# A change to a kernel

A Trainium2 kernel in raw Bass. Each change is traced through the code before it is run; then its result is given, and at the end why.

## The inputs

From the reference program:

~~~python
kernel_name = 'mk_gnn_preln_d4_gnn_r64_9f0d3f'
~~~

The reference program's inputs, by name, type and shape:

~~~text
x: float32 [50000, 128]
src: int32 [25000]
dst: int32 [25000]
edge_attr_16: float32 [25000, 16]
L0_gnn_Ws: float32 [5, 128, 128]
L0_gnn_Wes: float32 [5, 16, 128]
L0_gnn_a_srcs: float32 [5, 128]
L0_gnn_a_dsts: float32 [5, 128]
L0_gnn_a_edges: float32 [5, 128]
L0_gnn_biases: float32 [5, 128]
L0_gnn_mid_ws: float32 [3, 128, 128]
L1_gnn_W: float32 [128, 128]
L1_gnn_b_lin: float32 [128]
L1_gnn_alpha: float32 [1, 4, 64]
L1_gnn_bias: float32 [128]
L2_gnn_nbr_w: float32 [128, 128]
L2_gnn_self_w: float32 [128, 128]
L2_gnn_b: float32 [128]
L3_gnn_Ws0: float32 [128, 256]
L3_gnn_Wn0: float32 [128, 256]
L3_gnn_b0: float32 [256]
L3_gnn_Ws1: float32 [256, 256]
L3_gnn_Wn1: float32 [256, 256]
L3_gnn_b1: float32 [256]
L3_gnn_Ws2: float32 [256, 128]
L3_gnn_Wn2: float32 [256, 128]
L3_gnn_b2: float32 [128]
~~~

## The kernel

This version passes the check below. Parts that the changes do not touch are left out, as marked.

~~~python
import math
from contextlib import ExitStack
import concourse.bass as bass
from concourse import mybir
F32 = mybir.dt.float32
I32 = mybir.dt.int32
U8 = mybir.dt.uint8
ACT = mybir.ActivationFunctionType
ALU = mybir.AluOpType
AX = mybir.AxisListType.X
P = 128
D = 128
MAC = 512
K4 = MAC // P
# ... lines 15 to 45 left out
def edge_rows(t, m):
    v = t.rearrange("(m k p) f -> m p k f", p=P, k=K4)
    return v[m] if isinstance(m, int) else v[bass.ds(m, 1)].rearrange("a p k f -> p (a k) f")
def chunk(t, m, w):
    return t[:, m * w:(m + 1) * w] if isinstance(m, int) else t[:, bass.ds(m * w, w)]
# ... lines 51 to 56 left out
        self.EM = -(-e // MAC)
# ... lines 58 to 60 left out
def pairs(nc_eng, count, body):
    if count // 2 > 0:
        with nc_eng.Fori(0, count // 2) as i:
            body(i * 2, (0, 1))
    if count % 2:
        body(count - 1, (0,))
def prepare_edges(nc, c, src, dst, ea):
    d, S = c.d, Signals(nc, "edges")
    QP, ET, E, NP = d.QP, d.ET, d.E, d.NP
    qf, rem = E // 256, E % 256
    n1 = (E - 1) // 256
    with ExitStack() as st:
        def sb(name, shape, dt=F32):
            return st.enter_context(nc.sbuf_tensor(f"{S.tag}_{name}", shape, dt))
# ... lines 75 to 128 left out
            v.tensor_copy(dR[:], di[:]).then_inc(S("rows"), 1)
# ... lines 130 to 141 left out
            v.tensor_scalar(c.last[:, 255:256], dR[:, 255:256], nf[:], None, ALU.not_equal).then_inc(S("last"), 1)
# ... lines 143 to 188 left out
def prepare_tiles(nc, c):
    d, S = c.d, Signals(nc, "tiles")
    with ExitStack() as st:
        def sb(name, shape, dt=F32):
            return st.enter_context(nc.sbuf_tensor(f"{S.tag}_{name}", shape, dt))
        db = [sb(f"db{i}", [P, MAC]) for i in range(2)]
        sbc = [sb(f"sbc{i}", [P, MAC]) for i in range(2)]
        sf = [sb(f"sf{i}", [P, 2 * MAC], U8) for i in range(2)]
# ... lines 197 to 205 left out
        def _(sp):
            def load(m, pars):
                for b in pars:
                    g = m + b
                    sp.wait_ge(S("bfree"), g + 1)
                    sp.sem_inc(S("sp_pass"), 1)
                    sp.dma_start(db[b][:], bcast(c.dstRow, g)).then_inc(S(f"d_in{b}"), 16)
                    sp.dma_start(sbc[b][:], bcast(c.srcRow, g)).then_inc(S(f"s_in{b}"), 16)
# ... lines 214 to 269 left out
def prepare_weights(nc, c, w):
    d, S = c.d, Signals(nc, "weights")
    QP, EL_ROWS = d.QP, 256
    qf, rem = d.E // 256, d.E % 256
    with ExitStack() as st:
        def sb(name, shape, dt=F32):
            return st.enter_context(nc.sbuf_tensor(f"{S.tag}_{name}", shape, dt))
# ... lines 277 to 413 left out
class Norm:
    def __init__(self, st, nc, S, name, par):
        def sb(n, shape):
            return [st.enter_context(nc.sbuf_tensor(f"{S.tag}_{name}_{n}{i}", shape, F32)) for i in range(par)]
        self.S, self.name = S, name
# ... lines 419 to 421 left out
        S, n = self.S, self.name
# ... lines 423 to 426 left out
        S, n = self.S, self.name
# ... lines 428 to 433 left out
        S, n = self.S, self.name
# ... lines 435 to 437 left out
        S, n = self.S, self.name
# ... lines 439 to 441 left out
        S, n = self.S, self.name
# ... lines 443 to 445 left out
        S, n = self.S, self.name
# ... lines 447 to 456 left out
        S, n = self.S, self.name
# ... lines 458 to 463 left out
        last = pe.transpose(out[:, k * P:(k + 1) * P], src[:, k, :], ident)
# ... lines 465 to 467 left out
        last = pe.transpose(out[:, k, :], src[:, k * P:(k + 1) * P], ident)
# ... lines 469 to 471 left out
        last = pe.matmul(out[:, k, 0:w.shape[1]], hT[:, k * P:(k + 1) * P], w, start=True, stop=True)
    last.then_inc(done, 1)
FLY = 4
# ... lines 475 to 486 left out
def store_rows(sp, S, nm, n, table, g, b, buf, stores, name="st"):
    if isinstance(g, int) and g == nm - 1:
        before = (b - 1) % FLY
        sp.wait_ge(S(f"{name}{before}"), ((g - 1 - before) // FLY) * stores * 16 + 16 * n)
    sp.sem_inc(S("sp_pass"), 1)
# ... lines 492 to 507 left out
class PoolJobs:
    def __init__(self, st, nc, c, S, width=D):
        self.c, self.S = c, S
        def sb(name, shape, dt):
            return [st.enter_context(nc.sbuf_tensor(f"{S.tag}_{name}{j}", shape, dt)) for j in range(c.d.U)]
# ... lines 513 to 519 left out
        S, n = self.S, len(out_in)
        for out, src in out_in:
# ... lines 522 to 533 left out
        c, S, d = self.c, self.S, self.c.d
# ... lines 535 to 543 left out
        c, S = self.c, self.S
# ... lines 545 to 562 left out
        c, S = self.c, self.S
# ... lines 564 to 575 left out
def nodes_gat(nc, c, x):
    d, S = c.d, Signals(nc, "gatn")
    N, NM = d.N, d.NM
    with ExitStack() as st:
        def each(name, shape, dt=F32):
            return [st.enter_context(nc.sbuf_tensor(f"{S.tag}_{name}{i}", shape, dt)) for i in range(FLY)]
# ... lines 582 to 592 left out
        psR = [st.enter_context(nc.psum_tensor(f"{S.tag}_psR{i}", [P, MAC], F32)) for i in range(FLY)]
        psT = [st.enter_context(nc.psum_tensor(f"{S.tag}_psT{i}", [P, MAC], F32)) for i in range(FLY)]
        block = st.enter_context(nc.Block())
        def k4(q):
            return q[:].rearrange("p (k f) -> p k f", k=K4)
# ... lines 598 to 607 left out
        def _(sp):
            def load(gb):
                for g, b in gb:
                    sp.wait_ge(S("xb"), g + 1)
                    sp.sem_inc(S("sp_pass"), 1)
                    sp.dma_start(xin[b][:], node_rows(x, g, N)).then_inc(S(f"x_load{b}"), 16)
# ... lines 614 to 641 left out
        def _(v):
            v.sem_inc(S("xb"), FLY)
            v.sem_inc(S("hp5_used"), FLY)
            def loaded(gb):
                for g, b in gb:
                    v.wait_ge(S(f"x_load{b}"), (g - b) * (16 // FLY) + 16)
# ... lines 648 to 821 left out
class Runs:
    def __init__(self, st, nc, c, S):
        self.c, self.S = c, S
        self.low = st.enter_context(nc.sbuf_tensor(f"{S.tag}_low", [4, c.d.QP + 1], F32))
        self.zero = st.enter_context(nc.sbuf_tensor(f"{S.tag}_zero", [4, c.d.QP + 1], F32))
        self.back = st.enter_context(nc.sbuf_tensor(f"{S.tag}_back", [4, c.d.QP + 1], F32))
# ... lines 828 to 830 left out
        S = self.S
# ... lines 832 to 843 left out
        S, q = self.S, self.c.d.QP
# ... lines 845 to 863 left out
    def tensor(self, pe, name, kind, heads, out):
        S, q, c = self.S, self.c.d.QP, self.c
# ... lines 866 to 870 left out
        carried = ends[0:heads, 1:q + 1] if kind == "spread" else ends[0:heads, 0:q]
        pe.transpose(self.psC[0:q, 0:heads], carried, c.ident[0:heads, 0:heads]).then_inc(S(name + "_carry"), 1)
def edge_degrees(nc, c):
    d, S = c.d, Signals(nc, "degrees")
    q = d.QP
    with ExitStack() as st:
        def sb(name, h=1):
            return st.enter_context(nc.sbuf_tensor(f"{S.tag}_{name}", [P, h, 256], F32))
# ... lines 879 to 912 left out
class Gather:
    def __init__(self, st, nc, c, S, width, dt=F32):
        self.c, self.S, self.U = c, S, c.d.U
        self.ring = [st.enter_context(nc.sbuf_tensor(f"{S.tag}_ring{j}", [P, K4, width], dt)) for j in range(self.U)]
        self.ix = [st.enter_context(nc.sbuf_tensor(f"{S.tag}_ix{j}", [P, K4], I32)) for j in range(self.U)]
    def rows(self, pool, table, idx):
        S, U = self.S, self.U
# ... lines 920 to 937 left out
def rows_of_dst(nc, c, tag, table, target, scores=False):
    d, S = c.d, Signals(nc, tag)
    with ExitStack() as st:
# ... lines 941 to 948 left out
                sp.sem_inc(S("sp_pass"), 1)
# ... lines 950 to 952 left out
        def _(v):
            def use(m, j):
                if scores:
                    v.tensor_copy(chunk(c.SL, m, K4), g.ring[j][:, :, D])
                    v.tensor_copy(chunk(c.SD, m, K4), g.ring[j][:, :, D + 1]).then_inc(S("cols"), 1)
                    v.wait_ge(S("cols"), m + 1)
# ... lines 959 to 968 left out
def gather_sources(nc, c, l):
    d, S = c.d, Signals(nc, f"src{l}")
    H = 4 if l == 5 else 1
    with ExitStack() as st:
# ... lines 973 to 978 left out
        def _(act):
            g.each(act, lambda m, j: act.activation(chunk(c.G, m, MAC).rearrange("p (k f) -> p k f", k=K4),
                                                    g.ring[j][:, :, 0:D], ACT.Copy).then_inc(S("g_copied"), 1))
# ... lines 982 to 991 left out
def attention(nc, c, l):
    d, S = c.d, Signals(nc, f"att{l}")
    H = 4 if l == 5 else 1
    q = d.QP
    with ExitStack() as st:
        def sb(name):
            return st.enter_context(nc.sbuf_tensor(f"{S.tag}_{name}", [P, H, 256], F32))
        s, sf, u, y, z = sb("s"), sb("sf"), sb("u"), sb("y"), sb("z")
# ... lines 1000 to 1008 left out
        def cols(t):
            return t[:, 0:d.ET * H].rearrange("p (t h) -> p t h", h=H)
        @block.tensor
        def _(pe):
# ... lines 1013 to 1022 left out
            for ps, t in ((psS, s), (psD, sf)):
# ... lines 1024 to 1027 left out
                last.then_inc(S("turned_back"), 1)
        @block.scalar
        def _(act):
# ... lines 1031 to 1033 left out
            act.activation(sf[0:q], sf[0:q], ACT.Exp).then_inc(S("exp"), 1)
        @block.vector
        def _(v):
# ... lines 1037 to 1058 left out
            v.tensor_tensor(sf[0:q], sf[0:q], z[0:q], ALU.subtract).then_inc(S("sf_less"), 1)
# ... lines 1060 to 1066 left out
            v.tensor_tensor(sf[0:q], sf[0:q], u[0:q], ALU.mult).then_inc(S("weights"), 1)
            v.wait_ge(S("turned_back"), 2)
# ... lines 1069 to 1073 left out
def pairs_ahead(eng, count, body):
    even = count // 2 * 2
    if even > 2:
        with eng.Fori(0, even // 2 - 1) as i:
            body(i * 2, (0, 1), (0, 1))
    if even:
        body(even - 2, (0, 1), tuple(range(count - even)))
    if count - even:
        body(even, (0,), ())
def gat_messages(nc, c, l):
    d, S = c.d, Signals(nc, f"msg{l}")
    H = 4 if l == 5 else 1
    TW = c.TW[l]
    with ExitStack() as st:
        def two(name, shape, dt=F32):
            return [st.enter_context(nc.sbuf_tensor(f"{S.tag}_{name}{i}", shape, dt)) for i in range(2)]
        def bank(name, shape):
            return [st.enter_context(nc.psum_tensor(f"{S.tag}_{name}{i}", shape, F32)) for i in range(2)]
        same, carried = two("same", [P, MAC], U8), two("carried", [P, MAC], U8)
        hd, s32 = two("hd", [P, K4, TW]), two("s32", [P, MAC])
        gw, hw, agg = two("gw", [P, MAC]), two("hw", [P, MAC]), two("agg", [P, MAC])
# ... lines 1095 to 1097 left out
        rows = two("rows", [P, K4, D + 8])
        ix = two("ix", [P, K4], I32)
        scrap = two("scrap", [P, 1])
        psA, psM, psR = bank("psA", [P, MAC]), bank("psM", [P, MAC]), bank("psR", [P, K4, 256])
# ... lines 1102 to 1106 left out
        def k4(t):
            return t[:].rearrange("p (k f) -> p k f", k=K4)
        def loaded(eng, what, g, b):
            eng.wait_ge(S(f"{what}_in{b}"), (g - b) * 8 + 16)
        @block.sync
        def _(sp):
            def fetch(what, buf, src, free, g, b):
                sp.wait_ge(S(free), g + 1)
                sp.sem_inc(S("sp_pass"), 1)
                sp.dma_start(buf, src).then_inc(S(f"{what}_in{b}"), 16)
            def early(m, pars):
                for b in pars:
                    g = m + b
                    fetch("same", same[b][:], chunk(c.SF, g * 2, MAC), "s32", g, b)
                    fetch("hd", hd[b][:], edge_rows(c.HP[l][d.N:, :], g), "hw", g, b)
            def late(m, pars):
                for b in pars:
                    g = m + b
                    fetch("carried", carried[b][:], chunk(c.SF, g * 2 + 1, MAC), "agg3", g, b)
            def body(m, pars, ahead):
                early(m + 2, ahead)
                for b in pars:
                    g = m + b
                    if 1 <= l <= 3:
                        fetch("extra", extra[b][:], chunk(c.X0T, g, MAC), extra_used, g, b)
                    if l >= 4:
                        fetch("extra", k4(extra[b]), edge_rows(c.XD, g), extra_used, g, b)
                late(m + 2, ahead)
# ... lines 1135 to 1138 left out
        def _(pool):
            def weigh(m, pars):
                for b in pars:
                    g = m + b
                    pool.wait_ge(S("msg"), g + 1)
                    pool.tensor_tensor(gw[b][:].rearrange("p (a f) -> p a f", f=D // H),
                                       chunk(c.G, g, MAC).rearrange("p (a f) -> p a f", f=D // H),
                                       chunk(c.AL, g, K4 * H).unsqueeze(2).broadcast_to([P, K4 * H, D // H]),
                                       ALU.mult).then_inc(S("gw"), 1)
            def body(m, pars, ahead):
                weigh(m + 2, ahead)
                if l == 5:
                    for b in pars:
# ... lines 1152 to 1155 left out
                        pool.tensor_copy(ix[b][:], chunk(c.canonI, g, K4)).then_inc(S("ix"), 1)
# ... lines 1157 to 1162 left out
            if l == 5:
                for b in range(2):
                    pool.dma_start(scrap[b][:], c.ident[:, 0:1]).then_inc(S(f"put{b}"), 16)
# ... lines 1166 to 1171 left out
        def _(v):
            v.sem_inc(S("hw"), 2)
            v.sem_inc(S("agg3"), 1)
# ... lines 1175 to 1178 left out
            v.sem_inc(S("cols"), 2)
            v.memset(agg[1][:, MAC - 1:MAC], 0.0).then_inc(S("agg3"), 1)
            def own_rows(m, pars):
                for b in pars:
                    g = m + b
                    loaded(v, "hd", g, b)
                    v.wait_ge(S("msg"), g + 1)
                    v.tensor_tensor(hw[b][:].rearrange("p (a f) -> p a f", f=D // H),
                                    hd[b][:, :, 0:D].rearrange("p k (h f) -> p k h f", h=H) if H > 1 else hd[b][:, :, 0:D],
                                    chunk(c.AF, g, K4 * H).unsqueeze(2).broadcast_to([P, K4 * H, D // H]),
                                    ALU.mult).then_inc(S("hw"), 1)
            def carry(m, pars):
                for b in pars:
                    g = m + b
                    loaded(v, "carried", g, b)
                    v.wait_ge(S("msg"), g + 3)
                    for k in range(K4):
                        v.wait_ge(S(f"agg{(k - 1) % 4}"), g + (1 if k else 2))
                        before = agg[b][:, k * P - 1:k * P] if k else agg[1 - b][:, MAC - 1:MAC]
                        v.scalar_tensor_tensor(out=agg[b][:, k * P:(k + 1) * P], in0=carried[b][:, k * P:(k + 1) * P],
                                               scalar=before, in1=psA[b][:, k * P:(k + 1) * P],
                                               op0=ALU.mult, op1=ALU.add).then_inc(S(f"agg{k}"), 1)
            def body(m, pars, ahead):
                if l >= 4:
                    own_rows(m + 2, ahead)
                for b in pars:
# ... lines 1205 to 1207 left out
                    if l == 0:
                        v.wait_ge(S("agg3"), g + 3)
                        v.tensor_scalar(hT[b][:], agg[b][:], c.b0col[:], None, ALU.add).then_inc(S("x0"), 1)
                    elif l < 4:
                        v.wait_ge(S("agg3"), g + 3)
                        v.scalar_tensor_tensor(out=mix[b][:], in0=agg[b][:], scalar=1.0 - ALPHA, in1=extra[b][:],
                                               op0=ALU.mult, op1=ALU.add).then_inc(S("mixed"), 1)
                    else:
# ... lines 1216 to 1221 left out
                        v.tensor_tensor(k4(mix[b]), k4(psM[b]), bias[:].unsqueeze(1).broadcast_to([P, K4, D]), ALU.add).then_inc(S("x_bias"), 1)
# ... lines 1223 to 1242 left out
                if l == 4:
                    for b in pars:
# ... lines 1245 to 1247 left out
                        v.tensor_tensor(rows[b][:], psR[b][:, :, 0:D + 8], c.blin[:].unsqueeze(1).broadcast_to([P, K4, D + 8]),
                                        ALU.add).then_inc(S("rows"), 1)
                if l < 5:
                    HN = 4 if l == 4 else 1
                    for b in pars:
                        g = m + b
                        v.wait_ge(S("rows"), g + 1)
                        v.tensor_copy(chunk(c.SL, g, K4 * HN).rearrange("p (k h) -> p k h", h=HN), rows[b][:, :, D:D + HN])
                        v.tensor_copy(chunk(c.SD, g, K4 * HN).rearrange("p (k h) -> p k h", h=HN),
                                      rows[b][:, :, D + HN:D + 2 * HN]).then_inc(S("cols"), 1)
# ... lines 1258 to 1261 left out
        def _(act):
            act.sem_inc(S("s32"), 2)
            for b in range(2):
                for name in (["x0_out"] if l == 0 else ["x_out"] if l == 4 else []) + (["rows_out"] if l < 5 else []):
                    act.dma_start(scrap[b][:], c.ident[:, 0:1]).then_inc(S(f"{name}{b}"), 16)
                    act.wait_ge(S(f"{name}{b}"), 16)
            def widen(m, pars):
                for b in pars:
                    g = m + b
                    loaded(act, "same", g, b)
                    act.wait_ge(S("msg"), g + 1)
                    act.activation(s32[b][:], same[b][:], ACT.Copy).then_inc(S("s32"), 1)
            def body(m, pars, ahead):
                widen(m + 2, ahead)
                if l == 0:
                    for b in pars:
                        g = m + b
                        act.wait_ge(S("x0s"), g + 1)
                        act.dma_start(chunk(c.X0T, g, MAC), mix[b][:]).then_inc(S(f"x0_out{b}"), 16)
# ... lines 1281 to 1285 left out
                if l == 4:
                    for b in pars:
                        g = m + b
                        act.wait_ge(S("x_sum"), g + 3)
                        act.dma_start(edge_rows(c.XD, g), k4(mix[b])).then_inc(S(f"x_out{b}"), 16)
                    for b in pars:
                        ln.root(act, b, m + b)
                    for b in pars:
                        ln.apply(act, b, m + b, k4(z[b]), k4(mix[b]), S("r"))
                    for b in pars:
                        g = m + b
                        act.wait_ge(S("rT_ps"), g + 1)
                        act.activation(hT[b][:], psM[b][:], ACT.Copy).then_inc(S("hT"), 1)
                if l < 4:
                    for b in pars:
                        g = m + b
                        act.wait_ge(S("projected"), g + 3)
                        act.wait_ge(S("cols"), g + 1)
                        act.wait_ge(S(f"rows_out{b}"), (g - b) * 8 + 16)
                        act.activation(rows[b][:, :, 0:NW], psR[b][:, :, 0:NW], ACT.Copy).then_inc(S("rows"), 1)
                if l < 5:
                    for b in pars:
                        g = m + b
                        act.wait_ge(S("rows"), g + 1)
                        act.dma_start(edge_rows(c.HP[l + 1][d.N:, :], g), rows[b][:, :, 0:NW]).then_inc(S(f"rows_out{b}"), 16)
            widen(0, tuple(range(min(2, d.EM))))
            pairs_ahead(act, d.EM, body)
# ... lines 1313 to 1316 left out
        def _(pe):
# ... lines 1318 to 1320 left out
            def sums(m, pars):
                for b in pars:
                    g = m + b
                    pe.wait_ge(S("gw"), g + 1)
                    pe.wait_ge(S("hw"), g + 3)
                    pe.wait_ge(S("s32"), g + 3)
                    pe.wait_ge(S("agg3"), g + 1)
                    for k in range(K4):
                        col = slice(k * P, (k + 1) * P)
                        pe.matmul(psA[b][:, col], gw[b][:, col], s32[b][:, col], start=True, stop=False)
                        last = pe.matmul(psA[b][:, col], hw[b][:, col], c.ident[:], start=False, stop=True)
                    last.then_inc(S("msg"), 1)
            def body(m, pars, ahead):
# ... lines 1334 to 1337 left out
                        pe.matmul(psM[b][:], c.M[:, l - 1, :], mix[b][:], start=True, stop=True).then_inc(S("mid"), 1)
                if l >= 4:
                    for b in pars:
                        g = m + b
                        pe.wait_ge(S("agg3"), g + 3)
                        turn_back(pe, k4(psM[b]), agg[b], c.ident[:], S("turned"))
                sums(m + 2, ahead)
                if l == 4:
                    for b in pars:
                        g = m + b
                        pe.wait_ge(S("r"), g + 1)
                        turn(pe, psM[b], k4(z[b]), c.ident[:], S("rT_ps"))
                if l < 5:
# ... lines 1351 to 1358 stand in the diff
    S.end()
def singly(body):
    return lambda m, pars: [body(m, (b,)) for b in pars]
def sum_by_source(nc, c):
    d, S = c.d, Signals(nc, "bysrc")
    with ExitStack() as st:
        def two(name, shape, dt=F32):
            return [st.enter_context(nc.sbuf_tensor(f"{S.tag}_{name}{i}", shape, dt)) for i in range(2)]
        x, r, rows = two("x", [P, K4, D]), two("r", [P, K4, D]), two("rows", [P, K4, D])
        sbc, same = two("sbc", [P, MAC]), two("same", [P, K4, MAC])
        gix, pix = two("gix", [P, K4], I32), two("pix", [P, K4], I32)
        scrap = st.enter_context(nc.sbuf_tensor(f"{S.tag}_scrap", [P, K4 + 1], F32))
# ... lines 1371 to 1374 left out
        def _(pool):
            def gathers(g, b):
                pool.wait_ge(S("r"), g + 1)
                pool.sem_inc(S("pool_pass"), 1)
                pool.tensor_copy(gix[b][:], chunk(c.idxD, g, K4)).then_inc(S("gix"), 1)
                pool.wait_ge(S("gix"), g + 1)
                pool.sem_inc(S("pool_pass"), 1)
                for k in range(K4):
                    pool.indirect_dma_start(out=x[b][:, k, :], out_offset=None, in_=c.X2,
                                            in_offset=bass.IndirectOffsetOnAxis(ap=gix[b][:, k:k + 1], axis=0)
                                            ).then_inc(S(f"slot{b}"), 16)
            def adds(g, b):
# ... lines 1387 to 1389 left out
                pool.tensor_copy(pix[b][:], chunk(c.accI, g, K4)).then_inc(S("pix"), 1)
                pool.wait_ge(S("pix"), g + 1)
                pool.sem_inc(S("pool_pass"), 1)
                for k in range(K4):
                    pool.indirect_dma_start(out=c.NS, out_offset=bass.IndirectOffsetOnAxis(ap=pix[b][:, k:k + 1], axis=0),
                                            in_=rows[b][:, k, :], in_offset=None, bounds_check=d.NP + MAC - 1,
                                            oob_is_err=True, compute_op=ALU.add).then_inc(S("put"), 16)
            for k in range(K4 + 1):
                pool.dma_start(scrap[:, k:k + 1], c.ident[:, 0:1]).then_inc(S("put"), 16)
            for g in range(min(2, d.EM)):
                gathers(g, g)
            if d.EM // 2 > 1:
                with pool.Fori(0, d.EM // 2 - 1) as i:
                    for b in range(2):
                        gathers(i * 2 + b + 2, b)
                        adds(i * 2 + b, b)
            for g in range(max(d.EM // 2 - 1, 0) * 2, d.EM):
                if g + 2 < d.EM:
                    gathers(g + 2, g % 2)
# ... lines 1409 to 1411 left out
        def _(sp):
            def body(m, pars):
                for b in pars:
                    g = m + b
                    sp.wait_ge(S("same"), g + 1)
                    sp.sem_inc(S("sp_pass"), 1)
                    sp.dma_start(sbc[b][:], chunk(c.srcRow.rearrange("(a e) -> a e", a=1), g, MAC).broadcast_to([P, MAC])).then_inc(S(f"s_in{b}"), 16)
            pairs(sp, d.EM, singly(body))
        @block.vector
        def _(v):
            v.sem_inc(S("same"), 2)
            def body(m, pars):
                for b in pars:
                    g = m + b
                    v.wait_ge(S(f"s_in{b}"), (g - b) * 8 + 16)
                    v.wait_ge(S("summing"), g + 1)
                    for k in range(K4):
                        last = v.tensor_scalar(same[b][:, k, :], sbc[b][:], c.srcF[:, bass.ds(g * 4 + k, 1)], None, ALU.is_equal)
                    last.then_inc(S("same"), 1)
                for b in pars:
                    v.wait_ge(S(f"slot{b}"), m * 32 + 64)
                ln.vector(v, [(m + b, b) for b in pars], x)
            pairs(v, d.EM, singly(body))
        @block.scalar
        def _(act):
            act.sem_inc(S("r"), 2)
            def body(m, pars):
                for b in pars:
                    ln.root(act, b, m + b)
                for b in pars:
                    act.wait_ge(S("summing"), m + b + 1)
                    ln.apply(act, b, m + b, r[b], x[b], S("r"))
                for b in pars:
                    g = m + b
                    act.wait_ge(S("summing"), g + 3)
                    act.wait_ge(S("put"), g * 64 + 16)
                    act.activation(rows[b][:], ps[b][:], ACT.Copy).then_inc(S("summed"), 1)
            pairs(act, d.EM, singly(body))
        @block.tensor
        def _(pe):
            pe.sem_inc(S("summing"), 2)
            def body(m, pars):
                for b in pars:
                    g = m + b
                    pe.wait_ge(S("r"), g + 3)
                    pe.wait_ge(S("same"), g + 3)
# ... lines 1458 to 1470 left out
def nodes_sage(nc, c, out):
    d, S = c.d, Signals(nc, "sagen")
    N, NM = d.N, d.NM
    with ExitStack() as st:
        def each(name, shape, dt=F32):
            return [st.enter_context(nc.sbuf_tensor(f"{S.tag}_{name}{i}", shape, dt)) for i in range(FLY)]
# ... lines 1477 to 1482 left out
        psA = [st.enter_context(nc.psum_tensor(f"{S.tag}_psA{i}", [P, MAC], F32)) for i in range(FLY)]
# ... lines 1484 to 1486 left out
        def k4(t):
            return t[:].rearrange("p (k f) -> p k f", k=K4)
# ... lines 1489 to 1504 left out
        def _(sp):
            def load(gb, follows):
                for g, b in gb:
                    if follows:
                        sp.wait_ge(S("nsT"), g + 1 - FLY)
                        sp.sem_inc(S("sp_pass"), 1)
                    sp.dma_start(ns[b][:], node_rows(c.NS[0:N, :], g, N)).then_inc(S(f"ns_load{b}"), 16)
                for g, b in gb:
                    if follows:
                        sp.wait_ge(S("xa"), g + 1 - FLY)
                        sp.sem_inc(S("sp_pass"), 1)
                    sp.dma_start(xin[b][:], node_rows(c.X2, g, N)).then_inc(S(f"x_load{b}"), 16)
# ... lines 1517 to 1520 left out
            def landed(gb, name, stores, free):
                for g, b in gb:
                    sp.wait_ge(S(f"{name}{b}"), (g - b) * (16 * stores // FLY) + 16 * stores)
                    sp.sem_inc(S(free), 1)
# ... lines 1525 to 1527 left out
            def body(gb, ahead, after):
                table(gb, 1, "h0row", hrow[0], c.H[0][0:N, :], 3, "st")
                load(after, True)
                front_out(ahead)
                table(gb, 2, "h1row", hrow[1], c.H[1][0:N, :], 3, "st")
                landed(ahead, "front_st", 2, "front_free")
                table(gb, 3, "fin", fin, out, 3, "st")
                landed(gb, "st", 3, "rows_free")
# ... lines 1536 to 1541 left out
        def _(v):
# ... lines 1543 to 1555 left out
            def front(gb):
                for g, b in gb:
                    v.wait_ge(S("nbr"), g + 1)
                    v.tensor_tensor(nb[b][:], k4(psA[b]), row(c.b2nrow), ALU.add).then_inc(S("nb"), 1)
                for g, b in gb:
                    v.wait_ge(S("self"), g + 1)
                    v.wait_ge(S("x3_kept"), g + 1)
                    v.tensor_tensor(x3[b][:], k4(psB[b]), xin[b][:], ALU.add).then_inc(S("xa"), 1)
# ... lines 1564 to 1570 left out
            def hidden_rows(gb, s):
                for g, b in gb:
                    v.wait_ge(S(f"back{s}"), g + 1)
# ... lines 1574 to 1576 left out
                    v.tensor_copy(hrow[s][b][:, :, D:2 * D], k4(psB[b])).then_inc(S(f"h{s}row"), 1)
            def body(gb, ahead, after):
# ... lines 1579 to 1583 left out
                for g, b in gb:
                    v.wait_ge(S("last"), g + 1)
                    v.tensor_tensor(fin[b][:], k4(psA[b]), row(c.b3row), ALU.add).then_inc(S("fa"), 1)
# ... lines 1587 to 1598 left out
        def _(act):
            act.sem_inc(S("rows_free"), FLY)
            act.sem_inc(S("front_free"), FLY)
            def copies(gb, out_, src, ready, done):
                for g, b in gb:
                    act.wait_ge(S(ready), g + 1)
                    act.activation(out_[b][:], src[b][:], ACT.Copy).then_inc(S(done), 1)
# ... lines 1606 to 1626 left out
            def body(gb, ahead, after):
                for g, b in gb:
                    hidden(g, b, 0)
                    if b < len(ahead):
                        norm0(ahead[b][0], b)
                turned(ahead)
                for g, b in gb[:2]:
                    hidden(g, b, 1)
                roots(ahead, ln1)
                for g, b in gb[2:]:
                    hidden(g, b, 1)
                roots(after, ln0)
                norm1(ahead)
# ... lines 1640 to 1648 left out
        def _(pe):
            def front(gb, follows):
                for g, b in gb:
# ... lines 1652 to 1656 left out
                    turn(pe, psB[b], r[b], c.ident[:], S("rTp"))
                for g, b in gb:
                    pe.wait_ge(S("nsT"), g + 1)
                    rows_of(pe, k4(psA[b]), nsT[b], c.W2n[:], S("nbr"))
                    pe.wait_ge(S("rT"), g + 1)
                    rows_of(pe, k4(psB[b]), rT[b], c.W2s[:], S("self"))
            def norm_turn(gb, follows):
                for g, b in gb:
# ... lines 1665 to 1667 left out
                    turn(pe, psB[b], r3[b], c.ident[:], S("r3Tp"))
            def turned_back(gb, s):
                for g, b in gb:
                    pe.wait_ge(S(f"relu{s}"), g + 1)
                    for o in range(2):
                        for k in range(K4):
                            last = pe.transpose(k4(ps[o][b])[:, k, :], hT[o][b][:, k * P:(k + 1) * P], c.ident[:])
                    last.then_inc(S(f"back{s}"), 1)
            def body(gb, ahead, after):
# ... lines 1677 to 1682 left out
                turned_back(gb, 0)
# ... lines 1684 to 1692 left out
                turned_back(gb, 1)
                for g, b in gb:
                    pe.wait_ge(S("h1row"), g + 1)
                    for k in range(K4):
                        for f in range(2):
                            last = pe.matmul(k4(psA[b])[:, k, :], hT[f][b][:, k * P:(k + 1) * P], c.Ws[2][:, f, :],
# ... lines 1699 to 1702 left out
            norm_turn(first, False)
            node_groups_two_ahead(pe, NM, body)
    S.end()
def sage_edges(nc, c, s, out):
    d, S = c.d, Signals(nc, f"sage{s}")
    FI, FO = (1, 2, 2)[s], (2, 2, 1)[s]
    table = (c.R3, c.H[0], c.H[1])[s]
    with ExitStack() as st:
        def two(name, shape, dt=F32):
            return [st.enter_context(nc.sbuf_tensor(f"{S.tag}_{name}{i}", shape, dt)) for i in range(2)]
        def bank(name):
            return [st.enter_context(nc.psum_tensor(f"{S.tag}_{name}{i}", [P, MAC], F32)) for i in range(2)]
        ring, gw = two("ring", [P, K4, FI * D]), two("gw", [P, K4, FI * D])
# ... lines 1716 to 1722 stand in the diff
        new = [two(f"new{o}_", [P, MAC]) for o in range(FO)]
        rows = two("rows", [P, K4, FO * D])
# ... lines 1725 to 1731 stand in the diff
            return t[:].rearrange("p (k f) -> p k f", k=K4)
        @block.gpsimd
        def _(pool):
            def gathers(m, pars):
                for b in pars:
                    g = m + b
                    pool.wait_ge(S("gw"), g + 1)
                    pool.sem_inc(S("pool_pass"), 1)
                    pool.tensor_copy(gix[b][:], chunk(srcI if s == 0 else c.idxS, g, K4)).then_inc(S("gix"), 1)
                    pool.wait_ge(S("gix"), g + 1)
                    pool.sem_inc(S("pool_pass"), 1)
                    for k in range(K4):
                        pool.indirect_dma_start(out=ring[b][:, k, :], out_offset=None, in_=table,
                                                in_offset=bass.IndirectOffsetOnAxis(ap=gix[b][:, k:k + 1], axis=0)
                                                ).then_inc(S(f"slot{b}"), 16)
                    if second:
                        rows_d, table_d, free = second
                        pool.wait_ge(S(free), g + 1)
                        pool.sem_inc(S("pool_pass"), 1)
                        pool.tensor_copy(dix[b][:], chunk(c.idxD, g, K4)).then_inc(S("dix"), 1)
                        pool.wait_ge(S("dix"), g + 1)
                        pool.sem_inc(S("pool_pass"), 1)
                        for k in range(K4):
                            pool.indirect_dma_start(out=rows_d[b][:, k, :], out_offset=None, in_=table_d,
                                                    in_offset=bass.IndirectOffsetOnAxis(ap=dix[b][:, k:k + 1], axis=0)
                                                    ).then_inc(S(f"slot_dst{b}"), 16)
# ... lines 1758 to 1764 stand in the diff
                    pool.wait_ge(S("six"), g + 1)
                    pool.sem_inc(S("pool_pass"), 1)
                    for k in range(K4):
                        pool.indirect_dma_start(out=out, out_offset=bass.IndirectOffsetOnAxis(ap=six[b][:, k:k + 1], axis=0),
                                                in_=rows[b][:, k, :], in_offset=None, bounds_check=d.N - 1,
                                                oob_is_err=False).then_inc(S(f"put{b}"), 16)
            if s == 2:
                for b in range(2):
# ... lines 1773 to 1804 stand in the diff
                        sp.wait_ge(S(f"slot_dst{b}"), (g - b) * 32 + 64)
                        sp.sem_inc(S("sp_pass"), 1)
                        sp.dma_start(edge_rows(c.XD, g), xd[b][:]).then_inc(S(f"xd_out{b}"), 16)
                    for b in pars:
                        sp.wait_ge(S(f"xd_out{b}"), m * 8 + 16)
# ... lines 1810 to 1818 stand in the diff
            if s == 0:
                v.tensor_scalar(srcI[:], c.srcF[:], 0.0, None, ALU.max).then_inc(S("src_idx"), 1)
# ... lines 1821 to 1877 stand in the diff
                    for o in range(FO):
# ... lines 1879 to 1884 stand in the diff
                        act.wait_ge(S("new"), (g + 1) * FO)
                        for o in range(2):
# ... lines 1887 to 1895 stand in the diff
        @block.tensor
        def _(pe):
            pe.sem_inc(S("sums"), 2)
# ... lines 1899 to 1910 stand in the diff
                            last = pe.matmul(psA[f][b][:, col], gw[b][:, k, f * D:(f + 1) * D], s32[b][:, col], start=True, stop=True)
                    last.then_inc(S("sums"), 1)
# ... lines 1913 to 1944 stand in the diff
def graph_kernel(nc, w, out, stop=99):
    c = Context()
    c.d = d = Dims(w["x"].shape[0], w["src"].shape[0])
    rows = d.N + d.EP
    c.TW = [D + 2] * 5 + [D + 8]
    with ExitStack() as st:
        def sb(name, shape, dt=F32):
            return st.enter_context(nc.sbuf_tensor(name, shape, dt))
        def dram(name, shape, dt=F32):
            return nc.dram_tensor(name, shape, dt).ap()
        c.HP = [dram(f"hp_table{l}", (rows, c.TW[l])) for l in range(6)]
        c.X2 = out if stop < 4 else dram("x2_table", (d.N, D))
        c.X3, c.R3 = dram("x3_table", (d.N, D)), dram("r3_table", (d.N, D))
        c.H = [dram(f"hidden_table{i}", (rows, 2 * D)) for i in range(2)]
# ... lines 1959 to 1961 left out
        c.SF = dram("same_dst_tiles", (P, d.EM * 2 * MAC), U8)
        c.XD = dram("x_of_dst", (d.EP, D))
        c.X0T = dram("x0_of_dst_T", (P, d.EP))
        c.HT = [dram("h1_of_dst_T", (2 * P, d.EP)), dram("h2_of_dst_T", (2 * P, d.EP))]
        c.ident, c.zero = sb("ident", [P, P]), sb("zero", [P, D])
        c.contF, c.contB, c.negF = sb("contF", [P, 4, 256]), sb("contB", [P, 4, 256]), sb("negF", [P, 4, 256])
        c.runF, c.runB, c.negRunF = sb("runF", [P, 256]), sb("runB", [P, 256]), sb("negRunF", [P, 256])
        c.last, c.negLast = sb("last", [P, 256]), sb("negLast", [P, 256])
# ... lines 1970 to 1984 left out
        with nc.sbuf_tensor("upper", [P, MAC], F32) as c.upper:
            prepare_edges(nc, c, w["src"], w["dst"], w["edge_attr_16"])
            prepare_tiles(nc, c)
        with nc.sbuf_tensor("alpha_M", [P, 3, D], F32) as c.AM, nc.sbuf_tensor("W_M", [P, 3, D], F32) as c.WM:
# ... lines 1989 to 1993 left out
        with nc.sbuf_tensor("source_rows", [P, d.ET * D], F32) as c.G:
# ... lines 1995 to 2019 left out
~~~

## The check

Each version is built for the chip and then run in the instruction-level simulator with its race detector on. The run must end, and the outputs must be finite and agree with the reference within bounds. A version can fail by a data race, a semaphore race, a deadlock, NaN or inf, wrong values, a read of memory that it has not written, or a refusal by the build. The simulator fills memory that was never written with NaN and refuses most reads of bytes that still belong to an earlier tile. The race detector takes semaphore waits and drains, with what follows from them, as order. Queue order serves between TensorE's matmuls and transposes, except in the row-tile case below; on another engine it does not order a compute instruction's write after an earlier compute instruction's read, whatever the distance. It also counts as data races, when nothing orders them, two engines on one PSUM bank and 32-partition quadrant, reads included; two matmuls from different row tiles of one tiling mode into one bank and quadrant; and two Pool instructions in which different Q7 cores both read or both write the same 16 partitions, the cores being counted from each operand's start partition. A wait on an engine's compute instruction covers its earlier compute instructions. Most reads of SBUF or PSUM bytes last written under another tensor's name are refused, padding included.

## Change 1, to the kernel above

~~~diff
--- before.py
+++ after.py
@@ -1351,8 +1351,6 @@
                     for b in pars:
                         g = m + b
                         pe.wait_ge(S("hT" if l else "x0"), g + (1 if l else 3))
-                        if l == 0:
-                            pe.wait_ge(S("cols"), g + 1)
                         rows_of(pe, psR[b], hT[b], W_next, S("projected"))
             sums(0, tuple(range(min(2, d.EM))))
             pairs_ahead(pe, d.EM, body)
@@ -1716,7 +1714,7 @@
         gix, six = two("gix", [P, K4], I32), two("six", [P, K4], I32)
         dix = two("dix", [P, K4], I32)
         srcI = st.enter_context(nc.sbuf_tensor(f"{S.tag}_srcI", [P, d.ET], I32))
-        sf, s32 = two("sf", [P, 2 * MAC], U8), two("s32", [P, MAC])
+        same, carried, s32 = two("same", [P, MAC], U8), two("carried", [P, MAC], U8), two("s32", [P, MAC])
         agg = [two(f"agg{f}_", [P, MAC]) for f in range(FI)]
         own = [two(f"own{f}_", [P, MAC]) for f in range(FI)]
         hd, xd = two("hd", [P, K4, D]), two("xd", [P, K4, D])
@@ -1725,7 +1723,8 @@
         scrap = two("scrap", [P, 1])
         psA, psO = [bank("psA0"), bank("psA1")], [bank("psO0"), bank("psO1")]
         block = st.enter_context(nc.Block())
-        n_in = 16 * (1 if s == 0 else 3 if s == 1 else 4)
+        made = "rows" if s < 2 else "result"
+        lead = tuple(range(min(2, d.EM)))
         second = {0: (hd, c.R3, "own_turned"), 1: (xd, c.X3, "xd_free")}.get(s)
         stores = [f"new_out{o}_" for o in range(FO)] + ["rows_out"] if s < 2 else []
         def k4(t):
@@ -1758,7 +1757,7 @@
             def scatters(m, pars):
                 for b in pars if s == 2 else ():
                     g = m + b
-                    pool.wait_ge(S("result"), g + 1)
+                    pool.wait_ge(S("result"), g + 3)
                     pool.wait_ge(S(f"put{b}"), (g - b) * 32 + 16)
                     pool.sem_inc(S("pool_pass"), 1)
                     pool.tensor_copy(six[b][:], chunk(c.canonI, g, K4)).then_inc(S("six"), 1)
@@ -1773,32 +1772,42 @@
                     pool.dma_start(scrap[b][:], c.ident[:, 0:1]).then_inc(S(f"put{b}"), 16)
             if s == 0:
                 pool.wait_ge(S("src_idx"), 1)
-            gathers(0, (0, 1))
-            if d.EM // 2 > 1:
-                with pool.Fori(1, d.EM // 2) as i:
-                    gathers(i * 2, (0, 1))
-                    scatters(i * 2 - 2, (0, 1))
-            gathers(d.EM - 1, (0,))
-            scatters(d.EM - 3, (0, 1))
-            scatters(d.EM - 1, (0,))
+            def body(m, pars, ahead):
+                scatters(m, pars)
+                gathers(m + 4, ahead)
+            even = d.EM // 2 * 2
+            gathers(0, lead)
+            gathers(2, tuple(range(min(2, d.EM - 2))))
+            if even > 4:
+                with pool.Fori(0, even // 2 - 2) as i:
+                    body(i * 2, (0, 1), (0, 1))
+            for m in range(max(even - 4, 0), d.EM, 2):
+                body(m, tuple(range(min(2, d.EM - m))), tuple(range(max(min(2, d.EM - m - 4), 0))))
             if s == 2:
                 for b in range(2):
                     pool.wait_ge(S(f"put{b}"), 16 + 64 * ((d.EM + 1 - b) // 2))
         @block.sync
         def _(sp):
-            def load(m, pars):
-                for b in pars:
-                    g = m + b
-                    sp.wait_ge(S("dense"), g + 1)
-                    if s == 2:
-                        sp.wait_ge(S("result2"), g + 1)
-                    sp.sem_inc(S("sp_pass"), 1)
-                    sp.dma_start(sf[b][:], chunk(c.SF, g, 2 * MAC)).then_inc(S(f"in{b}"), 16)
+            def fetch(what, buf, src, free, g, b):
+                sp.wait_ge(S(free), g + 1)
+                sp.sem_inc(S("sp_pass"), 1)
+                sp.dma_start(buf, src).then_inc(S(f"{what}_in{b}"), 16)
+            def early(m, pars):
+                for b in pars:
+                    fetch("same", same[b][:], chunk(c.SF, (m + b) * 2, MAC), "s32", m + b, b)
+            def late(m, pars):
+                for b in pars:
+                    fetch("carried", carried[b][:], chunk(c.SF, (m + b) * 2 + 1, MAC), "agg3", m + b, b)
+            def body(m, pars, ahead):
+                early(m + 2, ahead)
+                for b in pars:
+                    g = m + b
                     if s:
                         for f in range(2):
-                            sp.dma_start(own[f][b][:], chunk(c.HT[s - 1][f * P:(f + 1) * P, :], g, MAC)).then_inc(S(f"in{b}"), 16)
+                            fetch(f"own{f}_", own[f][b][:], chunk(c.HT[s - 1][f * P:(f + 1) * P, :], g, MAC), "dense", g, b)
                     if s == 2:
-                        sp.dma_start(xd[b][:], edge_rows(c.XD, g)).then_inc(S(f"in{b}"), 16)
+                        fetch("xd", xd[b][:], edge_rows(c.XD, g), "result", g, b)
+                late(m + 2, ahead)
                 if s == 1:
                     for b in pars:
                         g = m + b
@@ -1810,9 +1819,11 @@
                         sp.sem_inc(S("xd_free"), 1)
             if s == 1:
                 sp.sem_inc(S("xd_free"), 2)
-            pairs(sp, d.EM, load)
-        def loaded(eng, g, b):
-            eng.wait_ge(S(f"in{b}"), (g - b) * (n_in // 2) + n_in)
+            early(0, lead)
+            late(0, lead)
+            pairs_ahead(sp, d.EM, body)
+        def loaded(eng, what, g, b):
+            eng.wait_ge(S(f"{what}_in{b}"), (g - b) * 8 + 16)
         @block.vector
         def _(v):
             v.sem_inc(S("gw"), 2)
@@ -1821,57 +1832,69 @@
             for f in range(FI):
                 last = v.memset(agg[f][1][:, MAC - 1:MAC], 0.0)
             last.then_inc(S("agg3"), 1)
-            if s == 2:
-                v.sem_inc(S("result2"), 2)
-            def body(m, pars):
+            v.sem_inc(S("agg3"), 1)
+            v.sem_inc(S(made), 2)
+            def weigh(m, pars):
                 for b in pars:
                     g = m + b
                     v.wait_ge(S(f"slot{b}"), (g - b) * 32 + 64)
                     v.wait_ge(S("sums"), g + 1)
                     v.tensor_tensor(gw[b][:], ring[b][:], chunk(c.invdeg, g, K4).unsqueeze(2).broadcast_to([P, K4, FI * D]),
                                     ALU.mult).then_inc(S("gw"), 1)
-                for b in pars:
-                    g = m + b
-                    loaded(v, g, b)
+            def carry(m, pars):
+                for b in pars:
+                    g = m + b
+                    loaded(v, "carried", g, b)
                     v.wait_ge(S("sums"), g + 3)
                     for k in range(K4):
-                        v.wait_ge(S(f"agg{(k - 1) % 4}"), g + 1)
+                        v.wait_ge(S(f"agg{(k - 1) % 4}"), g + (1 if k else 2))
                         for f in range(FI):
                             before = agg[f][b][:, k * P - 1:k * P] if k else agg[f][1 - b][:, MAC - 1:MAC]
-                            last = v.scalar_tensor_tensor(out=agg[f][b][:, k * P:(k + 1) * P], in0=sf[b][:, MAC + k * P:MAC + (k + 1) * P],
+                            last = v.scalar_tensor_tensor(out=agg[f][b][:, k * P:(k + 1) * P], in0=carried[b][:, k * P:(k + 1) * P],
                                                           scalar=before, in1=psA[f][b][:, k * P:(k + 1) * P], op0=ALU.mult, op1=ALU.add)
                         last.then_inc(S(f"agg{k}"), 1)
+            def result(m, pars):
                 for b in pars:
                     g = m + b
                     v.wait_ge(S("back"), g + 1)
                     if s < 2:
                         v.wait_ge(S(f"rows_out{b}"), (g - b) * 8 + 16)
                         for o in range(2):
-                            last = v.tensor_copy(rows[b][:, :, o * D:(o + 1) * D], k4(psA[o][b]))
+                            last = v.tensor_copy(rows[b][:, :, o * D:(o + 1) * D], k4(psO[o][b]))
                         last.then_inc(S("rows"), 1)
                     else:
+                        loaded(v, "xd", g, b)
                         v.wait_ge(S(f"put{b}"), (g - b) * 32 + 16)
-                        v.tensor_tensor(rows[b][:], k4(psA[0][b]), xd[b][:], ALU.add).then_inc(S("result"), 1)
-                        v.wait_ge(S("result"), g + 1)
-                        v.sem_inc(S("result2"), 1)
-            pairs(v, d.EM, body)
+                        v.tensor_tensor(rows[b][:], k4(psO[0][b]), xd[b][:], ALU.add).then_inc(S("result"), 1)
+            def body(m, pars, ahead):
+                if s == 2:
+                    result(m, pars)
+                weigh(m + 2, ahead)
+                carry(m + 2, ahead)
+                if s < 2:
+                    result(m, pars)
+            weigh(0, lead)
+            carry(0, lead)
+            pairs_ahead(v, d.EM, body)
         @block.scalar
         def _(act):
+            act.sem_inc(S("s32"), 2)
             for b in range(2):
                 for name in stores:
                     act.dma_start(scrap[b][:], c.ident[:, 0:1]).then_inc(S(f"{name}{b}"), 16)
                     act.wait_ge(S(f"{name}{b}"), 16)
-            def body(m, pars):
-                for b in pars:
-                    g = m + b
-                    loaded(act, g, b)
+            def widen(m, pars):
+                for b in pars:
+                    g = m + b
+                    loaded(act, "same", g, b)
                     act.wait_ge(S("sums"), g + 1)
-                    act.activation(s32[b][:], sf[b][:, 0:MAC], ACT.Copy).then_inc(S("s32"), 1)
-                if s == 0:
-                    for b in pars:
-                        g = m + b
-                        act.wait_ge(S("own_turned"), g + 3)
-                        act.activation(own[0][b][:], psA[1][b][:], ACT.Copy).then_inc(S("own"), 1)
+                    act.activation(s32[b][:], same[b][:], ACT.Copy).then_inc(S("s32"), 1)
+            def own_rows(m, pars):
+                for b in pars if s == 0 else ():
+                    act.wait_ge(S("own_turned"), m + b + 3)
+                    act.activation(own[0][b][:], psA[1][b][:], ACT.Copy).then_inc(S("own"), 1)
+            def body(m, pars, ahead):
+                widen(m + 2, ahead)
                 for b in pars:
                     g = m + b
                     act.wait_ge(S("dense"), g + 3)
@@ -1879,6 +1902,7 @@
                         if s < 2:
                             act.wait_ge(S(f"new_out{o}_{b}"), (g - b) * 8 + 16)
                         act.activation(new[o][b][:], psO[o][b][:], ACT.Relu, bias=c.bcol[s][:, o:o + 1]).then_inc(S("new"), 1)
+                own_rows(m + 2, ahead)
                 if s < 2:
                     for b in pars:
                         g = m + b
@@ -1887,9 +1911,11 @@
                             act.dma_start(chunk(c.HT[s][o * P:(o + 1) * P, :], g, MAC), new[o][b][:]).then_inc(S(f"new_out{o}_{b}"), 16)
                     for b in pars:
                         g = m + b
-                        act.wait_ge(S("rows"), g + 1)
+                        act.wait_ge(S("rows"), g + 3)
                         act.dma_start(edge_rows(c.H[s][d.N:, :], g), rows[b][:]).then_inc(S(f"rows_out{b}"), 16)
-            pairs(act, d.EM, body)
+            widen(0, lead)
+            own_rows(0, lead)
+            pairs_ahead(act, d.EM, body)
             for b in range(2):
                 for name in stores:
                     act.wait_ge(S(f"{name}{b}"), 16 + 16 * ((d.EM + 1 - b) // 2))
@@ -1899,12 +1925,12 @@
             pe.sem_inc(S("dense"), 2)
             if s == 0:
                 pe.sem_inc(S("own_turned"), 2)
-            def body(m, pars):
+            def sums(m, pars):
                 for b in pars:
                     g = m + b
                     pe.wait_ge(S("gw"), g + 3)
-                    pe.wait_ge(S("s32"), g + 1)
-                    pe.wait_ge(S("psA_free"), g + 1)
+                    pe.wait_ge(S("s32"), g + 3)
+                    pe.wait_ge(S("agg3"), g + 1)
                     for f in range(FI):
                         for k in range(K4):
                             col = slice(k * P, (k + 1) * P)
@@ -1913,32 +1939,37 @@
                     if s == 0:
                         pe.wait_ge(S(f"slot_dst{b}"), (g - b) * 32 + 64)
                         turn(pe, psA[1][b], hd[b], c.ident[:], S("own_turned"))
+            def turned_back(m, pars):
+                for b in pars:
+                    g = m + b
+                    pe.wait_ge(S("new"), (g + 1) * FO)
+                    for o in range(FO):
+                        for k in range(K4):
+                            last = pe.transpose(k4(psO[o][b])[:, k, :], new[o][b][:, k * P:(k + 1) * P], c.ident[:])
+                    last.then_inc(S("back"), 1)
+            def body(m, pars, ahead):
                 for b in pars:
                     g = m + b
                     if s == 0:
                         pe.wait_ge(S("own"), g + 1)
                     else:
-                        loaded(pe, g, b)
-                    pe.wait_ge(S("agg3"), g + 2)
+                        loaded(pe, "own0_", g, b)
+                        loaded(pe, "own1_", g, b)
+                    pe.wait_ge(S(made), g + 1)
+                    pe.wait_ge(S("agg3"), g + 3)
                     for o in range(FO):
                         for f in range(FI):
                             col = slice(o * P, (o + 1) * P)
                             pe.matmul(psO[o][b][:], c.Ws[s][:, f, col], own[f][b][:], start=(f == 0), stop=False)
                             last = pe.matmul(psO[o][b][:], c.Wn[s][:, f, col], agg[f][b][:], start=False, stop=(f == FI - 1))
                     last.then_inc(S("dense"), 1)
-                for b in pars:
-                    g = m + b
-                    pe.wait_ge(S("new"), (g + 1) * FO)
-                    for o in range(FO):
-                        for k in range(K4):
-                            last = pe.transpose(k4(psA[o][b])[:, k, :], new[o][b][:, k * P:(k + 1) * P], c.ident[:])
-                    last.then_inc(S("back"), 1)
-                for b in pars:
-                    g = m + b
-                    pe.wait_ge(S("rows" if s < 2 else "result"), g + 1)
-                    pe.sem_inc(S("psA_free"), 1)
-            pe.sem_inc(S("psA_free"), 2)
-            pairs(pe, d.EM, body)
+                if s == 2:
+                    turned_back(m, pars)
+                sums(m + 2, ahead)
+                if s < 2:
+                    turned_back(m, pars)
+            sums(0, lead)
+            pairs_ahead(pe, d.EM, body)
     S.end()
 class Context:
     pass
~~~

### Trace

1. The diff, hunk by hunk.
 - `gat_messages` PE: for l == 0 the wait `cols >= g+1` before `rows_of(pe, psR[b], ...)` goes.
 - `sage_edges` buffers: `sf` (2×MAC U8) becomes `same` and `carried` (MAC U8 each).
 - `n_in` goes; `made`, `lead` arrive.
 - Pool: scatters wait `result >= g+3`; gathers run up to four groups ahead.
 - SP: `fetch` with one semaphore per buffer, on `s32`, `agg3`, `dense`, `result`.
 - DVE: `weigh`, `carry`, `result`; transposed output read from `psO`, not `psA`; pre-increments on `agg3` and `made`.
 - ACT: `widen`, `own_rows`, body.
 - PE: `sums` ahead, `turned_back` into `psO`; `psA_free` goes.

2. Removed `cols` wait, l == 0. Does psR[b] get overwritten while still read? For l < 4 the reader is ACT: `act.activation(rows[b][:, :, 0:NW], psR[b][:, :, 0:NW], ACT.Copy).then_inc(S("rows"), 1)`. Group g's matmul must follow ACT's read for g-2. PE now waits only `x0 >= g+3`, that is (pre-increment presumably 2 by the pattern) DVE's hT write of g. DVE's line before that write is `v.wait_ge(S("agg3"), g + 3)`. DVE body order: x0 of pair m follows, in program order, DVE's `v.wait_ge(S("rows"), g + 1)` of pair m-2, where `rows` is ACT's increment after reading psR. So DVE at pair m has waited rows >= m (both groups of the previous pair), then incremented x0 on a later instruction. PE's wait on x0 g+3 follows that wait. A wait with what follows from it counts as order, so the read of psR[b] at g-2 precedes. This closes, provided x0's waited count belongs to g, which the +3 and its single producer at g support.

3. Tail of pool: how many gathers and scatters? Body at m runs scatters(m), gathers(m+4). Suppose EM = 7: even = 6; gathers(0,(0,1)), gathers(2,(0,1)); Fori(0,1) body(0): gathers 4,5. The static loop starts at m = 2: ahead = min(2, 7-2-4=1) = 1, gathers 6; m = 4: none, scatters 4,5; m = 6: scatters 6. For EM = 8, Fori runs i = 0,1, gathers 4..7; then m = 4, 6. All groups are gathered once.

4. Does a gather at g wait on something that needs a later scatter? `gw >= g+1` with 2 pre-added needs weigh of g-2. For s == 2 pool scatters(m) wait `result >= g+3`; the pre-increment of `made` = "result" is 2, so this is result g. DVE result(m) precedes weigh(m+2) and needs only `back`, `xd`, and `put{b} >= (g-b)*32+16`. For g = 0, 16 is the scrap. For g = 2, b = 0: 80 = 16 + 64, the scatter of g = 0, which pool issues before. Gathers(m+4) wait gw >= m+5, that is weigh(m+2), which DVE reaches after result(m). No circle there: result(m) needs back(m), which needs new(m), dense(m), agg(m) from carry(m), earlier.
 For s = 0, gathers also wait `own_turned >= g+1`, 2 pre-added, that is the turn of g-2 in `sums`; for gathers(m+4), sums(m+2). For s = 1, `xd_free` g+1: two pre-added, SP's store of g-2. Gathers(2) waits xd_free 3, SP body 0 after `early(2)`, own fetch, `late(2)`, whose waits are examined next.

5. SP order. early(0): `s32 >= 1` and 2, met by ACT's pre-add of 2. late(0): `agg3 >= 1, 2`: DVE's memset +1 and sem_inc +1 give 2; met. body(0): early(2) needs s32 >= 3, 4: widen of 0 and 1. own fetch `dense >= 1, 2`: pre-add 2. xd: `result >= g+1` for s = 2: pre-add 2. late(2): `agg3 >= 3, 4`: carry(0), carry(1). carry(0) needs `carried_in0 >= 16`, sums >= 3. All upstream of SP's body. Then xd store for s = 1 needs slot_dst, gathers(0). For s = 1 the body ordering at m: own(m) waits dense >= m+1, so dense of m-2. Fine. No cycle on SP.

6. Is `agg3` a semaphore race? The values 1 and 2 come from `last.then_inc(S("agg3"), 1)` on a memset and then `v.sem_inc(S("agg3"), 1)` on the same engine. The sem_inc is a sequencer instruction and may fire before the memset completes. A wait `agg3 >= 1` could then be met by either increment. PE's sums(0) waits `agg3 >= 1`, and SP's late(0) waits 1; neither uses the memset data (PE's sums write psA). The first carry waits `agg3 >= g+2 = 2` at k = 0, needing both. The mate in the passing gat kernel has `v.sem_inc(S("agg3"), 1)` first, then the memset with +1. There the order is sem_inc then memset's completion, which always happens later; value 1 comes from the sem_inc only. Here the order is reversed: a pending memset increment and an immediate sem_inc on one queue. Can a wait for 1 be met by different increments? Yes if the sequencer does not drain. The Trainium skill's PSUM page says a sequencer instruction waits only for prior instructions to be dispatched, not completed. So the two increments are unordered in that account, and `sp.wait_ge(S("agg3"), 1)` on SP and PE's `agg3 >= 1` may be met by either.

7. Does other passing code show this form? In `gat_messages` every pre-add stands before the engine-attached one, and `v.sem_inc(S("result2"), 1)` in the old code follows an explicit `v.wait_ge(S("result"), g + 1)`. Old `body` had `xb`, `hp5_used` as lone sem_incs. Elsewhere `sp.sem_inc(S("sp_pass"), 1)` is on its own semaphore. So the passing code never puts a sem_inc directly behind an uncompleted instruction incrementing the same semaphore. Between memset and sem_inc here the diff shows no wait: the `+` line follows `last.then_inc(S("agg3"), 1)` directly.

8. PSUM. psO[o][b] now holds both dense output and transposes. Dense(g) waits `made >= g+1`, result of g-2, which read psO[.][b]; ACT's relu read of psO precedes `new`, on which turned_back waits `(g+1)*FO`. Is `new` pre-added? Not in the printed lines, and the passing code uses the same count. psA: sums(g) waits `agg3 >= g+1`, with two initial: carry of g-2 for k = 3, whose earlier reads are covered. For s = 0, psA[1][b] is the turned own rows: sums(g) turns after `gw`, `s32`, `agg3`; ACT's `own_rows(g-2)` read must precede. PE's body(m) waited `own >= g+1` for pair m before sums(m+2), so the read is ordered.

9. own[0][b] at s = 0: ACT writes own(m+2) after its `dense >= g+3` for pair m, the matmul reading it. agg[f][b]: carry(m+2) overwrites agg read by dense(m). DVE order at s < 2: weigh(m+2), carry(m+2), result(m). Carry waits sums >= m+2+3, and PE issues sums(m+2) after dense(m); a wait on PE's instruction covers earlier ones. same[b]: early waits s32. xd[b], s = 2: result of g-2. rows[b], s = 2: `put`. ACT's `rows >= g+3` matches two pre-added.

10. Weighing. Buffers and waits across the pipeline close, and no cycle appears. What remains is the `agg3` start: memset's completion increment and the following bare sem_inc meet in no fixed order, and SP and PE both wait for 1. That is present on every schedule, in each of the three `sage_edges` calls. The forecast is a semaphore race, with some doubt over whether the detector counts a same-engine sem_inc as ordered.

Verdict before the run: it fails with a semaphore race (chance of passing: 30 in 100).

### Result

The version failed with a semaphore race.

~~~text
SemaphoreRace: SP (I-16876) waits for semaphore $172 sage0_agg3 >= 1, which can be met by DVE (I-16934) (incremented it to 1) and also by DVE (I-16935) (incremented it to 2): on hardware the wait may pass after either.
~~~

## Why change 1 failed

Another version passed the same check. Against the failing version:

~~~diff
--- before.py
+++ after.py
@@ -1827,12 +1827,12 @@
         @block.vector
         def _(v):
             v.sem_inc(S("gw"), 2)
+            v.sem_inc(S("agg3"), 1)
             if s == 0:
                 v.tensor_scalar(srcI[:], c.srcF[:], 0.0, None, ALU.max).then_inc(S("src_idx"), 1)
             for f in range(FI):
                 last = v.memset(agg[f][1][:, MAC - 1:MAC], 0.0)
             last.then_inc(S("agg3"), 1)
-            v.sem_inc(S("agg3"), 1)
             v.sem_inc(S(made), 2)
             def weigh(m, pars):
                 for b in pars:
~~~

The code causes it: in `sage_edges` the DVE block runs `last.then_inc(S("agg3"), 1)` on a memset, then at once `v.sem_inc(S("agg3"), 1)`, with no wait between. The memset raises the count when it completes. The rule that decides the case is in the message, and the Trainium skill's PSUM page supports it: a sequencer instruction waits only for earlier ones to be dispatched. So either increment may come first.

SP's `late(0, lead)` fetches `carried[0]` after `agg3 >= 1`, so either can satisfy it. The message puts DVE I-16934 at 1 and I-16935 at 2, likely the memset and the `sem_inc`. PE's `pe.wait_ge(S("agg3"), g + 1)` at g = 0 is not exposed: `pe.wait_ge(S("gw"), g + 3)` stands before it and needs `weigh` of group 0, which DVE issues after both increments, and the wait on this compute instruction of DVE covers the earlier memset and `sem_inc`.

The repair puts the `sem_inc` ahead of the memset. Its increment then always comes first, so value 1 has one source: a cure of the ordering.

By the code, only the checker objects. The wait for 1 guards `carried[0]` and `psA` of slot 0, which the memset does not touch. The first carry, which reads the memset's column, waits `agg3` at g + 2 = 2 and so needs both increments. `gat_messages` has the same two increments with `v.sem_inc(S("agg3"), 1)` first, and that order protected it.

The trace in hindsight. The forecast was right. Step 6 decided it, by the same two increments and SP wait that the message reports. The result settles step 10's doubt: a same-engine `sem_inc` behind an uncompleted memset is not taken as ordered.

Step 7 is false in "Old `body` had `xb`, `hp5_used` as lone sem_incs": those two stand in `nodes_gat`, not in the replaced body. Its "the passing code never puts" covers left-out lines.

Steps 6 and 10 are false in naming PE's wait beside SP's: PE has already waited for `gw` at 3, so both increments have come before it waits for `agg3`.

Step 2 rests on left-out lines for the `x0` pre-increment ("presumably 2"). Step 10's "each of the three `sage_edges` calls" rests on calls not printed; the message names only `sage0`.

To carry over. Where a change adds a bare `sem_inc` to a semaphore that an engine instruction also increments, check whether it stands behind that instruction with no wait between, and whether any wait asks for a count that either could supply first.
